# A change to a kernel

A Trainium2 kernel in raw Bass. Each change is traced through the code before it is run; then its result is given, and at the end why.

## The inputs

From the reference program:

~~~python
kernel_name = 'mk_adaln_d1_jaxref_r4_29dfa2'
~~~

The reference program's inputs, by name, type and shape:

~~~text
L0_attn_x: float32 [2, 2048, 256]
L0_attn_Wq: float32 [256, 1024]
L0_attn_bq: float32 [1024]
L0_attn_Wk: float32 [256, 1024]
L0_attn_bk: float32 [1024]
L0_attn_Wv: float32 [256, 1024]
L0_attn_bv: float32 [1024]
L0_attn_Wo: float32 [1024, 256]
L0_attn_bo: float32 [256]
L0_ffn_wqkv: float32 [2, 256, 1536]
L0_ffn_q_scale: float32 [2, 64]
L0_ffn_k_scale: float32 [2, 64]
L0_ffn_wo: float32 [2, 512, 256]
L0_ffn_ln_g: float32 [2, 256]
L0_ffn_ln_b: float32 [2, 256]
L0_ffn_w1: float32 [2, 256, 1364]
L0_ffn_b1: float32 [2, 1364]
L0_ffn_w2: float32 [2, 682, 256]
L0_ffn_b2: float32 [2, 256]
L0_c: float32 [2, 256]
L0_wmod: float32 [256, 1536]
~~~

## The kernel

This version passes the check below. Parts that the changes do not touch are left out, as marked.

~~~python
from contextlib import ExitStack
import numpy as np
import concourse.bass as bass
from concourse import mybir
F32 = mybir.dt.float32
F32R = mybir.dt.float32r
BF16 = mybir.dt.bfloat16
ALU = mybir.AluOpType
ACT = mybir.ActivationFunctionType
AX_X = mybir.AxisListType.X
P = 128
B, N, D = 2, 2048, 256
HALVES = D // P
T = 512
CHUNKS = N // T
EPS = 1e-5
HEADS, DH = 16, 64
PAIRS = HEADS // 2
KT = N // P
CP = CHUNKS // 2
STEPS = CP * KT
PRING = 4
# ... lines 23 to 28 left out
QK_ITEMS, V_ITEMS = CHUNKS, 4
# ... lines 30 to 32 left out
RING_MAX = KT * CHUNKS
TURN_PLACES = (2, 1)
RING_PAIR = 2 * (RING_MAX + CP) + sum(TURN_PLACES) + V_ITEMS + WO_ITEMS
ALL_PAIRS = B * PAIRS
COUPLES = RING_MAX // 2
# ... lines 38 to 41 left out
LAYERS, LHEADS, WIN = 2, 8, 128
INNER = LHEADS * DH
LPAIRS = LHEADS // 2
WINDOWS = N // WIN
# ... lines 46 to 48 left out
SLOTS = 4
# ... lines 50 to 60 left out
def shape_constants():
    f = np.float32
    eye = np.eye(P, dtype=f)
    half = np.arange(0, DH, 2, dtype=f)
# ... lines 65 to 82 left out
def adaln_block(nc, x, Wq, bq, Wk, bk, Wv, bv, Wo, bo, wqkv, q_scale, k_scale, wo, ln_g, ln_b, w1, b1, w2, b2,
            c_in, wmod, eye, rot, masks, out):
    ctx = ExitStack()
    with ctx, nc.allow_non_contiguous_dma(reason="small per-feature vectors, a feature a partition"):
        def sb(name, shape, dt=F32, at=ctx):
            return at.enter_context(nc.sbuf_tensor(name, shape, dt))
        def sem(name):
            return ctx.enter_context(nc.semaphore(name))
# ... lines 91 to 110 left out
        h_next = sb("h_next", [P, KT, D], at=turned)
        turned.close()
        wqkv_h = [sb(f"w{n}_h", [P, HALVES, T], F32R) for n in "qkv"]
        qk_sq = sb("qk_sq", [P, 2 * INNER])
        early = ExitStack()
        x_last = sb("x_last", [P, 4, D], at=early)
        early.close()
# ... lines 118 to 138 stand in the diff
        x_tail = sb("x_tail", [P, 12, D], at=att)
        st_sum = sb("st_sum", [P, KT], at=att)
        st_neg = sb("st_neg", [P, B, KT], at=att)
        st_ssq = sb("st_ssq", [P, B, KT], at=att)
        st_var = sb("st_var", [P, B, KT], at=att)
        st_rs = sb("st_rs", [P, B, KT], at=att)
        squares = [sb("squares", [P, 2, D], at=att), o_raw[0][:].rearrange("p (t d) -> p t d", d=D)]
# ... lines 146 to 202 left out
        psum = ctx.enter_context(nc.psum_tensor("psum", [P, 8, T], F32))
        QK_B, V_B, OL_B, NORM_AT = 4, 6, 7, 2
        S_BANK, O_BANK, M_BANK = 0, 4, 5
        id_in, c_raw, wm_in, bo_in = sem("id_in"), sem("c_raw"), sem("wm_in"), sem("bo_in")
        x0_in, x1_in = [sem(f"x0_in{q}") for q in range(QUADS)], sem("x1_in")
        sum_ok, neg_ok, sq_ok, var_ok, rs_ok, h0_ok = (sem(n) for n in ("sum_ok", "neg_ok", "sq_ok", "var_ok", "rs_ok", "h0_ok"))
        neg1_ok, sq1_ok, var1_ok, rs1_ok, h1_ok = (sem(n) for n in ("neg1_ok", "sq1_ok", "var1_ok", "rs1_ok", "h1_ok"))
        ht_full, ht_dve, ht_act = sem("ht_full"), sem("ht_dve"), sem("ht_act")
        vv_full, vv_ok, bo_full, gabo_ok, xt_full, xt_ok = (sem(n) for n in ("vv_full", "vv_ok", "bo_full", "gabo_ok", "xt_full", "xt_ok"))
        pm_full, pm_free, pm_turn, pm_neg = sem("pm_full"), sem("pm_free"), sem("pm_turn"), sem("pm_neg")
        cst = sem("cst")
        su_a, su_p, su_d = sem("su_a"), sem("su_p"), sem("su_d")
        bar = sem("bar")
        bar_left = sem("bar_left")
        ln_mu, ln_c, ln_sq, ln_var, ln_sd, ln_done = (sem("ln_" + s) for s in ("mu", "c", "sq", "var", "sd", "done"))
        ln_r = sem("ln_r")
        x_summed, sq_summed = sem("x_summed"), sem("sq_summed")
# ... lines 220 to 225 stand in the diff
        o_free, oT_ready = sem("o_free"), sem("oT_ready")
        mx_red, mrow = sem("mx_red"), sem("mrow")
        rcp_ok = sem("rcp_ok")
        ot_full, ot_tok = sem("ot_full"), sem("ot_tok")
        stored = [sem(f"stored{i}") for i in range(4)]
        mask_f_view = lp[:, 0:MASKS, :]
        tok_out = [lpT[:, i].rearrange("p s n -> p (s n)") for i in range(4)]
        lw_in, l1_in, msk_in, msk_ok = sem("lw_in"), sem("l1_in"), sem("msk_in"), sem("msk_ok")
        rot_ok, zp_ok = sem("rot_ok"), sem("zp_ok")
        hc_ok, qk_full, vl_full, sq_done, ss_done, rn_done = (sem(n) for n in ("hc_ok", "qk_full", "vl_full", "sq_done", "ss_done", "rn_done"))
        ru_done, rot_done, qkT_full, qkT_read, vl_read, pc_done = (sem(n) for n in ("ru_done", "rot_done", "qkT_full", "qkT_read", "vl_read", "pc_done"))
        ls_full, lneg_done, lexp_done, lrcp_done, lp_done = (sem(n) for n in ("ls_full", "lneg_done", "lexp_done", "lrcp_done", "lp_done"))
        lpT_full, lpT_read, ol_full, ol_read, lo_full, lo_read = (sem(n) for n in ("lpT_full", "lpT_read", "ol_full", "ol_read", "lo_full", "lo_read"))
        ag_full, gelu_done, ug_done, y_read = (sem(n) for n in ("ag_full", "gelu_done", "ug_done", "y_read"))
        hc_hi, wa_hi, wa_lo = sem("hc_hi"), sem("wa_hi"), sem("wa_lo")
        w_hi, w_lo, hn_hi, ug_hi, ug_lo, down_done = (sem(n) for n in ("w_hi", "w_lo", "hn_hi", "ug_hi", "ug_lo", "down_done"))
        fin_ok = sem("fin_ok")
# ... lines 243 to 245 left out
        GROUPS = STEPS // 2
        SUM0_GROUP = (KT + 5) // 2
        def max_places(outs):
            weight = [4] * (GROUPS - 1) + [0]
            weight[0] = 1
# ... lines 251 to 257 stand in the diff
            last = which == LAST
            maxima, projects = not (last and hh), not last
            outs = () if which == FIRST or hh else range(1, 1 + WO_ITEMS // 2)
            turns = range(TURN_GROUP, TURN_GROUP + TWINS) if which == BRIDGE and hh == 0 else ()
            placed = max_places([*outs, *turns])
            order = [("scores", 0), ("scores", 1)]
# ... lines 264 to 279 stand in the diff
                    if projects:
                        order += [("proj_qk", i) for i in range(QK_ITEMS)]
                order += [("values", 2 * g), ("values", 2 * g + 1)]
                if g == SUM0_GROUP:
                    order.append(("sum", 0))
            if projects and hh == 1:
                order += [("proj_v", i) for i in range(V_ITEMS)]
            order.append(("sum", 1))
            if last and hh:
                order += [("out", j) for j in range(WO_ITEMS)]
            return order
        def places(kind, j, hh):
            if kind == "turn":
# ... lines 293 to 299 stand in the diff
                rows = []
                for kind, j in head_order(which, hh):
                    rows.append((kind, j, r))
                    r += places(kind, j, hh)
                plans.append(rows)
            assert RING_PAIR % RING == 0 and BRIDGE_PLACES % RING == 0
            assert which == LAST or r == RING_PAIR + (BRIDGE_PLACES if which == BRIDGE else 0)
            return plans
        PLAN = [pair_plan(which) for which in (FIRST, MIDDLE, BRIDGE, LAST)]
# ... lines 309 to 314 stand in the diff
            return p * RING_PAIR + (BRIDGE_PLACES if behind else 0)
        ASIDE = {}
        for n, item in enumerate([("qk", i) for i in range(QK_ITEMS)] + [("v", i) for i in range(V_ITEMS)]
                                 + [("bo", i) for i in range(4)] + [("x", k) for k in range(2 * TWINS)]):
            ASIDE.setdefault(1 + n, []).append(item)
# ... lines 320 to 324 left out
        def phase_end(eng, phase):
            eng.drain().then_inc(bar, 1)
            eng.wait_ge(bar, 5 * (phase + 1))
            eng.sem_inc(bar_left, 1)
# ... lines 329 to 334 left out
        def sum_mean(pe, n, done):
            pe.wait_ge(ln_c, n + 1)
            pe.wait_ge(x_summed, done)
            pe.matmul(psum[:, 0, :], ones_ln[:], x_sum[:], start=True, stop=True).then_inc(ln_mu, 1)
        def sum_variance(pe, n, par, done):
            pe.wait_ge(sq_summed, done)
# ... lines 341 to 432 left out
        def weight_part(k, w1, w2):
# ... lines 434 to 436 left out
            lo, hi, size = W2_PARTS[k - len(W1_PARTS)]
# ... lines 438 to 442 left out
        def _(sp):
# ... lines 444 to 446 left out
            sp.dma_start(wmod_sb, wmod.rearrange("(h p) n -> p h n", p=P)).then_inc(wm_in, 16)
            for q in range(QUADS):
# ... lines 449 to 458 stand in the diff
            def load_wv(hp):
# ... lines 460 to 467 stand in the diff
            def free_head(p, hh):
                sp.wait_ge(pj_dup, head_index(p, hh) * QK_ITEMS + QK_ITEMS)
# ... lines 470 to 475 stand in the diff
                    else:
                        sp.wait_ge(ring_full, OFF_RING + rb + VALUES_READ)
# ... lines 478 to 481 left out
                if which != FIRST:
                    sp.wait_ge(ring_full, OFF_RING + rb + place(which, 0, "out") + 1)
# ... lines 484 to 489 stand in the diff
            load_wv(0)
            sp.dma_start(bo_t[:], bo.rearrange("(m p) -> p m", p=P)).then_inc(bo_in, 16)
            sp.dma_start(bv_t[:], bv.rearrange("(m p) -> p m", p=P)).then_inc(bo_in, 16)
# ... lines 493 to 499 stand in the diff
            with sp.Fori(1, PAIRS - 1) as hp:
                pair(hp, False, hp, hp + 1, MIDDLE)
            pair(PAIRS - 1, False, PAIRS - 1, 0, BRIDGE)
            pair(PAIRS, True, 0, 1, MIDDLE)
# ... lines 504 to 510 stand in the diff
            def load_attention(l):
                at_l = slice(l, l + 1) if isinstance(l, int) else bass.ds(l, 1)
# ... lines 513 to 516 left out
                for j, v in ((0, q_scale), (2, k_scale)):
                    row = v[at_l, :]
                    sp.dma_start(scales[:, j, :], row.broadcast_to([P, DH])).then_inc(lw_in, 16)
                    for o in range(2):
                        sp.dma_start(scales[:, j + 1, o * 32:(o + 1) * 32], row[:, (1 - o) * 32:(2 - o) * 32].broadcast_to([P, 32])).then_inc(lw_in, 16)
            def load_mlp(l):
                at_l = slice(l, l + 1)
                for h in range(HALVES):
                    src = w1[at_l, h * P:(h + 1) * P, :].rearrange("o p (j n) -> (o p) j n", j=2)
                    plain = HID - TWIN
                    for lo, hi, at in ((0, plain, 0), (plain, HID, 2 * plain)):
                        sp.dma_start(w1_l[:, h, at:at + 2 * (hi - lo)].rearrange("p (j n) -> p j n", j=2), src[:, :, lo:hi]).then_inc(l1_in, 16)
# ... lines 529 to 533 left out
                for dst, src in ((vec_g, ln_g), (vec_b, ln_b), (vec_b2, b2)):
                    sp.dma_start(dst[:], src[at_l, :].rearrange("o (h p) -> p (o h)", p=P)).then_inc(l1_in, 16)
                for j in range(2):
                    sp.dma_start(vec_b1[:, j, 0:FULL_TILES], b1[at_l, j * HID:j * HID + full].rearrange("o (k p) -> p (o k)", p=P)).then_inc(l1_in, 16)
                    for t in range(FULL_TILES, HT):
                        o, size = HID_TILES[t]
                        lo = gate_row(t) * j
                        sp.dma_start(vec_b1[lo:lo + size, j, t:t + 1], b1[at_l, j * HID + o:j * HID + o + size].rearrange("o p -> p o")).then_inc(l1_in, 16)
# ... lines 542 to 549 left out
            for t in range(B * KT):
                sp.wait_ge(ot_tok, t + 1)
                sp.dma_start(out[t // KT, t % KT * P:(t % KT + 1) * P, :], tok_out[t % 4]).then_inc(stored[t % 4], 16)
            for i in range(4):
                sp.wait_ge(stored[i], B * (4 * KT))
            sp.sem_inc(bar_left, 1)
            phase_end(sp, PH_STORE)
        @block.gpsimd
        def _(pool):
            pool.memset(ones_ln[:], 1.0 / D)
            pool.memset(ones[:], 1.0)
            pool.memset(epst[:], EPS)
# ... lines 562 to 569 stand in the diff
                at = slice(4 * q, 4 * q + 4)
                pool.tensor_tensor(st_rs[:, b, at], st_var[:, b, at], minus_half[:, 0:1].broadcast_to([P, 4]), ALU.pow).then_inc((rs_ok, rs1_ok)[b], 1)
            for q in range(QUADS):
                pool.wait_ge(var_ok, q + 1)
                inverse_deviation(0, q)
            for q in range(QUADS):
                at = slice(4 * q, 4 * q + 4)
                pool.wait_ge(sq1_ok, 4 * (q + 1))
                pool.tensor_scalar(st_var[:, 1, at], st_ssq[:, 1, at], 1.0 / D, EPS, ALU.mult, ALU.add).then_inc(var1_ok, 1)
# ... lines 579 to 585 left out
            def head_sums(G):
                for cp in range(CP):
                    for i, kt in enumerate(POOL_SEQ):
                        n = G * (CP * POOL_OPS) + OFF_POOL + cp * POOL_OPS + i
                        pool.wait_ge(pool_sum, n)
                        if kt == JOIN:
                            pool.wait_ge(dve_sum, G * (CP * DVE_OPS) + OFF_DVE + (cp + 1) * DVE_OPS)
                            pool.tensor_tensor(acc_p[cp][:], acc_p[cp][:], acc_d[cp][:], ALU.add).then_inc(pool_sum, 1)
                            continue
                        pool.wait_ge(exp_done, G * STEPS + cp * KT + kt + 1)
# ... lines 596 to 602 left out
            for l in range(LAYERS):
# ... lines 604 to 622 left out
                def pool_window(b, i, r):
                    n, left, part = n0 + b * WINDOWS + i * SLOTS + r, windows_left(b, i, r), split_part(b, i, r)
# ... lines 625 to 638 left out
                def shifted_sum(c):
                    pool.wait_ge(ln_mu, MLP_N[l] + c)
                    lo, hi = (xf[:, h, columns(c // CHUNKS, c % CHUNKS * T, T, shifted=h)] for h in range(HALVES))
# ... lines 642 to 657 left out
        def _(act):
            act.wait_ge(c_raw, 16 * HALVES)
            act.activation(csil[:], csil[:], ACT.Silu).then_inc(su_a, 1)
            for s, n in ((ln_sd, 1), (qkT_read, 1), (vl_read, 1), (lpT_read, ITEMS)):
                act.sem_inc(s, n)
            def centred_squares(b, q):
                for t in range(4):
# ... lines 665 to 667 left out
                    act.activation(squares[b][:, i % 2, :], x_quads[b][q][:, t, :], ACT.Square, bias=st_neg[:, b, i:i + 1], accum_out=st_ssq[:, b, i:i + 1]).then_inc((sq_ok, sq1_ok)[b], 1)
            def next_means(q):
                if q == 0:
                    act.wait_ge(x1_in, 16 * QUADS)
                for t in range(4):
# ... lines 673 to 675 left out
                    act.activation(copies[:, i % 2, :], x_quads[1][q][:, t, :], ACT.Copy, scale=-1.0 / D, accum_out=st_neg[:, 1, i:i + 1]).then_inc(neg1_ok, 1)
            def next_squares(q):
                act.wait_ge(neg1_ok, 4 * (q + 1))
# ... lines 679 to 691 stand in the diff
                for h in range(HALVES):
                    op = act.activation(xT[:, b, h, i * D:(i + 1) * D], psum[:, 1 + k % 3, h * D:(h + 1) * D], ACT.Identity, bias=gabo[:, b, h:h + 1])
# ... lines 694 to 698 left out
            for q in range(QUADS):
                act.wait_ge(ht_full, HALVES * q + 2)
                act.activation(hT[:, 1, q * T:(q + 1) * T], psum[:, HALVES * (q % 2) + 1, :], ACT.Identity, bias=mod[:, 1, 0:1], scale=mod[:, 3, 0:1]).then_inc(ht_act, 1)
            project(0, 0, 4)
            project(1, 1)
            for i in range(V_ITEMS):
                act.wait_ge(vv_full, i + 1)
                act.activation(vv[:, i * V_TILES:(i + 1) * V_TILES, :], psum[:, i, :].rearrange("p (t d) -> p t d", d=P), ACT.Copy).then_inc(vv_ok, 1)
# ... lines 707 to 709 left out
            act.wait_ge(gabo_ok, B)
# ... lines 711 to 714 left out
            def read_out(G, cp):
                act.wait_ge(pv_done, G * STEPS + OFF_S + (cp + 1) * KT)
                act.wait_ge(oT_ready, G * CP + cp + 1)
                act.activation(o_raw[cp][:], psum[:, O_BANK, :], ACT.Copy).then_inc(o_free, 1)
            def exps(G):
                for t in range(STEPS):
                    act.wait_ge(s_full, G * STEPS + t + 1)
                    act.wait_ge(pv_done, G * STEPS + OFF_S + t - PRING + 1)
                    cp, kt = divmod(t - PRING, KT)
# ... lines 724 to 743 left out
            for l in range(LAYERS):
# ... lines 745 to 761 left out
                def exp_item(n, it):
                    act.wait_ge(lneg_done, n * ITEMS + it + 1)
                    for h in range(IH):
                        hh = it * IH + h
                        op = act.activation(lp[:, hh, :], psum[:, 2 * it + h // 2, (h % 2) * 2 * WIN:(h % 2 + 1) * 2 * WIN], ACT.Exp,
                                            bias=lneg[:, hh:hh + 1], scale=1.0, accum_out=lsum[:, hh:hh + 1])
# ... lines 768 to 794 left out
                def act_window(b, i, r):
                    n, left, part = n0 + b * WINDOWS + i * SLOTS + r, windows_left(b, i, r), split_part(b, i, r)
# ... lines 797 to 841 left out
        def _(dve):
# ... lines 843 to 872 left out
            dve.tensor_copy(mod[:], psum[:, 0, 0:12 * B].rearrange("p (j b) -> p j b", b=B)).then_inc(su_d, 1)
            dve.wait_ge(su_d, 1)
            for j0 in (2, 8):
                dve.tensor_scalar(mod[:, j0:j0 + 2, :], mod[:, j0:j0 + 2, :], 1.0, None, ALU.add).then_inc(su_d, 1)
            dve.wait_ge(su_d, 3)
            for q in range(QUADS):
                dve.wait_ge(ht_full, HALVES * q + 1)
                dve.tensor_scalar(hT[:, 0, q * T:(q + 1) * T], psum[:, HALVES * (q % 2), :], mod[:, 2, 0:1], mod[:, 0, 0:1], ALU.mult, ALU.add).then_inc(ht_dve, 1)
# ... lines 881 to 884 left out
            dve.tensor_scalar(gsize[:], gsize[:], 0.25, None, ALU.max).then_inc(su_d, 1)
            dve.wait_ge(su_d, 6)
# ... lines 887 to 898 stand in the diff
                dve.wait_ge(su_d, 8)
                for b in range(B):
                    dve.tensor_tensor(gabo[:, b, :], mod[:, 4:6, b:b + 1].rearrange("p k o -> p (k o)"), bo_all[:], ALU.mult).then_inc(gabo_ok, 1)
            for i in range(QK_ITEMS):
# ... lines 903 to 919 stand in the diff
                return psum[:, M_BANK + i % RING, :]
# ... lines 921 to 935 stand in the diff
                for h in range(HALVES):
                    op = dve.tensor_scalar(hT[:, h, i * D:(i + 1) * D], ps[:, h * D:(h + 1) * D], mod[:, 2 + h, 1:2], mod[:, h, 1:2], ALU.mult, ALU.add)
                op.then_inc(ring_free, count)
            def add_sum(G, cp, j):
                kt = SUM_DVE[j]
                dve.wait_ge(exp_done, G * STEPS + cp * KT + kt + 1)
                if j:
                    dve.wait_ge(dve_sum, G * (CP * DVE_OPS) + OFF_DVE + cp * DVE_OPS + j)
                    dve.tensor_tensor(acc_d[cp][:], acc_d[cp][:], prob[kt % PRING][:], ALU.add).then_inc(dve_sum, 1)
                else:
                    dve.tensor_copy(acc_d[cp][:], prob[kt % PRING][:]).then_inc(dve_sum, 1)
            def normalise(G, rb, i, hh, cp):
                ps = ring_wait(rb, i)
                dve.reciprocal(ps, ps).then_inc(rcp_ok, 1)
                dve.wait_ge(rcp_ok, G * CP + cp + 1)
                dve.wait_ge(o_free, G * CP + cp + 2)
# ... lines 952 to 955 left out
                op.then_inc(ring_free, 1)
                dve.wait_ge(ring_free, OFF_RING + RING + rb + i + 1)
                dve.sem_inc(oT_ready, 1)
            def out_tile(b, rb, i, j):
                ps = ring_wait(rb, i)
                c, m = divmod(j, HALVES)
                xs = xT[:, b, m, c * T:(c + 1) * T]
                dve.scalar_tensor_tensor(xs, ps, mod[:, 4 + m, b:b + 1], xs, ALU.mult, ALU.add).then_inc(ring_free, 1)
            def pair(p, behind, b, which):
                rb = ring_base(p, behind)
                for hh in range(2):
# ... lines 967 to 975 stand in the diff
                            next_hidden(rb, r, j, places(kind, j, hh))
                        elif kind == "values":
                            cp, kt = divmod(j, KT)
                            if kt in SUM_DVE:
                                add_sum(G, cp, SUM_DVE.index(kt))
                        elif kind == "sum":
# ... lines 982 to 1006 left out
            for l in range(LAYERS):
# ... lines 1008 to 1014 left out
                def rotate_start(n, w):
# ... lines 1016 to 1024 left out
                    for a in range(2):
                        dve.tensor_tensor(u[:, a], qk[:, a], tab[:, a, 0:1, :].broadcast_to([P, LHEADS, DH]), ALU.mult)
                        for o in range(2):
                            dst, src = slice(o * 32, (o + 1) * 32), slice((1 - o) * 32, (2 - o) * 32)
# ... lines 1029 to 1067 left out
                def residual(n, at):
                    b, w = at
                    dve.wait_ge(lo_full, n + 1)
                    cols = columns(b, w * WIN, WIN)
                    dve.tensor_tensor(xf[:, :, cols], xf[:, :, cols], psum[:, OL_B, 0:HALVES * WIN].rearrange("p (h n) -> p h n", n=WIN), ALU.add).then_inc(lo_read, 1)
                def dve_window(b, i, r):
                    n, left = n0 + b * WINDOWS + i * SLOTS + r, windows_left(b, i, r)
# ... lines 1075 to 1148 left out
        def _(pe):
# ... lines 1150 to 1156 left out
            pe.sem_inc(ring_full, OFF_RING + WO_ITEMS)
            pe.sem_inc(pv_done, OFF_S)
            pe.sem_inc(ln_var, 2)
            pe.sem_inc(down_done, 3)
# ... lines 1161 to 1180 left out
                pe.wait_ge(ht_dve, q + 1)
            def ring_slot(rb, r):
                pe.wait_ge(ring_free, OFF_RING + rb + r + 1)
# ... lines 1184 to 1192 stand in the diff
                for t in range(V_TILES):
                    tt = i * V_TILES + t
                    for h in range(HALVES):
                        mm = pe.matmul(ps[:, t * P:(t + 1) * P], hT[:, h, tt * P:(tt + 1) * P], wv_p[:, h, :],
                                       start=(h == 0), stop=(h == HALVES - 1))
                return mm
            def proj_v(rb, r, i, use):
                ps = ring_slot(rb, r)
# ... lines 1201 to 1211 stand in the diff
                pe.transpose(ps[0:KT, 0:P], mx1[:], identf[:]).then_inc(ring_full, count)
            def turn_next(rb, r, i, count):
                ring_slot(rb, r)
                if i == 0:
                    pe.wait_ge(h1_ok, QUADS)
                turn_twin(M_BANK + r % RING, twin(h_quads[1], i)).then_inc(ring_full, count)
            def projected(G, items):
                pe.wait_ge(pj_dup, G * QK_ITEMS + items)
                pe.wait_ge(pj_dve, G * QK_ITEMS + items)
            def scores(G, s, t):
                cp, kt = divmod(t, KT)
# ... lines 1223 to 1233 stand in the diff
                if s == 0 and t == 0 and which != FIRST:
                    pe.wait_ge(ring_free, OFF_RING + RING + rb + VALUES_READ)
                pe.wait_ge(exp_done, G * STEPS + t + 1)
                if kt == 0:
                    pe.wait_ge(o_free, G * CP + cp + 1)
                for j in range(2):
                    mm = pe.matmul(psum[j * DH:(j + 1) * DH, O_BANK, :], vv[:, kt, s * DH:(s + 1) * DH],
                                   prob[t % PRING][:, j * T:(j + 1) * T], start=(kt == 0), stop=(kt == KT - 1))
                mm.then_inc(pv_done, 1)
            def sums(G, rb, r, cp):
                ps = ring_slot(rb, r)
                pe.wait_ge(pool_sum, G * (CP * POOL_OPS) + OFF_POOL + (cp + 1) * POOL_OPS)
                for j in range(2):
                    mm = pe.matmul(ps[j * DH:(j + 1) * DH], ones[:], acc_p[cp][:, j * T:(j + 1) * T], start=True, stop=True)
                mm.then_inc(ring_full, 1)
            def out_tile(G, rb, r, j, use):
                c, m = divmod(j, HALVES)
                ps = ring_slot(rb, r)
                if j == 0:
                    pe.wait_ge(wo_in, 16 * use)
                    pe.wait_ge(oT_ready, G * CP + CP + CP)
                pe.matmul(ps, wo_p[:, m * P:(m + 1) * P], oT[:, c * T:(c + 1) * T], start=True, stop=True).then_inc(ring_full, 1)
            def pair(p, behind, which):
                rb = ring_base(p, behind)
# ... lines 1258 to 1271 stand in the diff
                            sums(G, rb, r, j)
                        elif kind == "turn":
                            turn(G + 1, rb, r, TURN_PLACES[hh])
                        elif kind == "turn_h":
                            turn_next(rb, r, j, places(kind, j, hh))
                        elif kind == "proj_qk":
                            if j % 2 == 0:
                                pe.wait_ge(exp_done, G * STEPS + STEPS - 1 + j // 2)
                            if j == 0 and which == BRIDGE and hh == 0:
                                pe.wait_ge(ring_free, OFF_RING + RING + rb + place(BRIDGE, 0, "turn_h") + 2)
                            proj_qk(G + 2, s, j, p + 2)
                        elif kind == "proj_v":
                            proj_v(rb, r, j, p + 2)
                        elif kind == "out":
                            if tail:
                                out_tile(G, rb, r, j, p + 1)
                            else:
                                out_tile(G - 1, rb, r, j, p)
# ... lines 1290 to 1300 stand in the diff
                projected(1, i + 1)
                values_product(psum[:, i, :], i).then_inc(vv_full, 1)
            def out_bias(part):
                m, half = divmod(part, 2)
# ... lines 1305 to 1329 left out
            for k in range(COUPLES):
                first_maxima(k)
                for kind, j in ASIDE.get(k, ()):
                    if kind == "qk":
                        proj_qk(1, 1, j, 1)
                    elif kind == "v":
                        first_values(j)
                    elif kind == "bo":
                        out_bias(j)
                    elif kind == "x":
# ... lines 1340 to 1346 stand in the diff
            pair(0, False, FIRST)
            for p in range(1, PAIRS - 1):
                pair(p, False, MIDDLE)
            pair(PAIRS - 1, False, BRIDGE)
            for p in range(PAIRS, ALL_PAIRS - 1):
# ... lines 1352 to 1356 left out
            for l in range(LAYERS):
# ... lines 1358 to 1436 left out
                def pe_window(b, i, r):
                    n, left = n0 + b * WINDOWS + i * SLOTS + r, windows_left(b, i, r)
# ... lines 1439 to 1478 left out
                def down(m, t):
# ... lines 1480 to 1483 left out
                    for h in range(HALVES):
                        cols = slice(h * P, (h + 1) * P)
# ... lines 1486 to 1537 left out
~~~

## The check

Each version is built for the chip and then run in the instruction-level simulator with its race detector on. The run must end, and the outputs must be finite and agree with the reference within bounds. A version can fail by a data race, a semaphore race, a deadlock, NaN or inf, wrong values, a read of memory that it has not written, or a refusal by the build. The simulator fills memory that was never written with NaN and refuses most reads of bytes that still belong to an earlier tile.

## Change 1, to the kernel above

~~~diff
--- before.py
+++ after.py
@@ -118,21 +118,23 @@
         lnr = [sb(f"lnr{i}", [P, T]) for i in range(2)]
         att = ExitStack()
         hT = sb("hT", [P, HALVES, N], at=att)
-        qhh = [sb(f"qhh{s}", [P, N], F32R, at=att) for s in range(2)]
-        qlm = [sb(f"qlm{s}", [DH + 1, N], F32R, at=att) for s in range(2)]
-        klh = [sb(f"klh{s}", [P, N], F32R, at=att) for s in range(2)]
-        kh1 = [sb(f"kh1{s}", [DH + 1, N], F32R, at=att) for s in range(2)]
+        qh = [sb(f"qh{s}", [P, N // 2], F32R, at=att) for s in range(2)]
+        ql = [sb(f"ql{s}", [P, N // 2], F32R, at=att) for s in range(2)]
+        kh = [sb(f"kh{s}", [P, N], F32R, at=att) for s in range(2)]
+        kl = [sb(f"kl{s}", [P, N], F32R, at=att) for s in range(2)]
+        nm = [sb(f"nm{s}", [P, N // 2], F32R, at=att) for s in range(2)]
+        one = sb("one", [P, P], F32R, at=att)
         vv = sb("vv", [P, KT, P], at=att)
-        wqk_h = [sb(f"wqk{s}", [P, HALVES, P], at=att) for s in range(2)]
+        wqk_h = [sb(f"wqk{s}", [P, HALVES, 3 * DH], at=att) for s in range(2)]
         wv_p = sb("wv_p", [P, HALVES, P], at=att)
-        bqk_h = [sb(f"bqk{s}", [P, 1], at=att) for s in range(2)]
+        bqk_h = [sb(f"bqk{s}", [P, 2], at=att) for s in range(2)]
         wo_p = sb("wo_p", [P, D], at=att)
         prob = [sb(f"prob{i}", [P, 2 * T], at=att) for i in range(PRING)]
         acc_p = [sb(f"accp{i}", [P, 2 * T], at=att) for i in range(CP)]
         acc_d = [sb(f"accd{i}", [P, 2 * T], at=att) for i in range(CP)]
         o_raw = [sb(f"o_raw{i}", [P, T], at=att) for i in range(CP)]
         oT = sb("oT", [P, N], at=att)
-        mx4 = sb("mx4", [P, KT, CHUNKS], at=att)
+        mx4 = sb("mx4", [P, 2, KT // 2, CHUNKS], at=att)
         mx1 = sb("mx1", [P, KT], at=att)
         nmx = sb("nmx", [KT, P], F32R, at=att)
         wmod_sb = hT[:, :, 0:6 * D]
@@ -220,6 +222,7 @@
         w_in = [sem(f"w_in{s}") for s in range(2)]
         wo_in, wv_in = sem("wo_in"), sem("wv_in")
         pj_full, pj_hi, pj_dup, pj_dve = sem("pj_full"), sem("pj_hi"), sem("pj_dup"), sem("pj_dve")
+        kl_in = [sem(f"kl_in{s}") for s in range(2)]
         ring_full, ring_free = sem("ring_full"), sem("ring_free")
         s_full, exp_done, pv_done = sem("s_full"), sem("exp_done"), sem("pv_done")
         pool_sum, dve_sum = sem("pool_sum"), sem("dve_sum")
@@ -251,7 +254,7 @@
             weight[SUM0_GROUP + 1:SUM0_GROUP + 3] = [0, 2]
             for g in outs:
                 weight[g] = 3
-            return [-(-RING_MAX * sum(weight[:g + 1]) // sum(weight)) for g in range(GROUPS)]
+            return [-(-COUPLES * sum(weight[:g + 1]) // sum(weight)) for g in range(GROUPS)]
         FIRST, MIDDLE, BRIDGE, LAST = 0, 1, 2, 3
         TURN_GROUP = 1 + WO_ITEMS // 2
         def head_order(which, hh):
@@ -264,16 +267,16 @@
             for g in range(GROUPS):
                 upto = placed[g] if maxima else 0
                 done = (placed[g - 1] if g else 0) if maxima else 0
-                tiles = [("max", j) for j in range(done, upto)]
+                couples = [("max", k) for k in range(done, upto)]
+                head = couples[:-1][:1]
+                middle = couples[1:-1]
+                tail = couples[-1:]
                 if g in outs:
-                    tiles += [("out", 2 * (g - 1)), ("out", 2 * (g - 1) + 1)]
+                    tail += [("out", 2 * (g - 1)), ("out", 2 * (g - 1) + 1)]
                 if g in turns:
-                    tiles.append(("turn_h", g - TURN_GROUP))
-                n = len(tiles)
-                cut0 = (n + 1) // 3
-                cut1 = cut0 + n // 3
+                    tail.append(("turn_h", g - TURN_GROUP))
                 if g + 1 < GROUPS:
-                    order += tiles[:cut0] + [("scores", 2 * g + 2)] + tiles[cut0:cut1] + [("scores", 2 * g + 3)] + tiles[cut1:]
+                    order += head + [("scores", 2 * g + 2)] + middle + [("scores", 2 * g + 3)] + tail
                 else:
                     if maxima:
                         order.append(("turn", 0))
@@ -293,7 +296,9 @@
                 return TURN_PLACES[hh]
             if kind == "turn_h":
                 return 2 if j == TWINS - 1 else 1
-            return int(kind in ("max", "sum", "out", "proj_v"))
+            if kind == "max":
+                return 2
+            return int(kind in ("sum", "out", "proj_v"))
         def pair_plan(which):
             plans, r = [], WO_ITEMS if which == FIRST else 0
             for hh in range(2):
@@ -309,6 +314,10 @@
         VALUES_READ = -1
         def place(which, hh, kind):
             return [r for k, _, r in PLAN[which][hh] if k == kind][-1]
+        def half(e):
+            return slice(e * DH, (e + 1) * DH)
+        def couple_columns(i):
+            return slice(i // 2 * T, (i // 2 + 1) * T)
         def head_index(p, hh):
             return p * 2 + hh
         def ring_base(p, behind):
@@ -449,10 +458,11 @@
                 sp.dma_start(x_quads[0][q], x[0, q * T:(q + 1) * T, :].rearrange("(t p) d -> p t d", p=P)).then_inc(x0_in[q], 16)
             def load_head(hexpr, s):
                 cols = slice(hexpr * DH, hexpr * DH + DH) if isinstance(hexpr, int) else bass.ds(hexpr * DH, DH)
-                for w, lo in ((Wq, 0), (Wk, DH)):
-                    sp.dma_start(wqk_h[s][:, :, lo:lo + DH], w[:, cols].rearrange("(h p) n -> p h n", p=P)).then_inc(w_in[s], 16)
-                sp.dma_start(bqk_h[s][0:DH, :], bq[cols].rearrange("(p o) -> p o", o=1)).then_inc(w_in[s], 16)
-                sp.dma_start(bqk_h[s][DH:P, :], bk[cols].rearrange("(p o) -> p o", o=1)).then_inc(w_in[s], 16)
+                for i, w in enumerate((Wq, Wk, Wq)):
+                    sp.dma_start(wqk_h[s][:, :, i * DH:(i + 1) * DH], w[:, cols].rearrange("(h p) n -> p h n", p=P)).then_inc(w_in[s], 16)
+                for e in range(2):
+                    sp.dma_start(bqk_h[s][half(e), e:e + 1], bq[cols].rearrange("(p o) -> p o", o=1)).then_inc(w_in[s], 16)
+                    sp.dma_start(bqk_h[s][half(1 - e), e:e + 1], bk[cols].rearrange("(p o) -> p o", o=1)).then_inc(w_in[s], 16)
             def load_wo(hp):
                 rows = slice(hp * P, hp * P + P) if isinstance(hp, int) else bass.ds(hp * P, P)
                 sp.dma_start(wo_p[:], Wo[rows, :]).then_inc(wo_in, 16)
@@ -460,8 +470,14 @@
                 cols = slice(hp * P, hp * P + P) if isinstance(hp, int) else bass.ds(hp * P, P)
                 sp.dma_start(wv_p[:], Wv[:, cols].rearrange("(h p) n -> p h n", p=P)).then_inc(wv_in, 16)
             def store_max(s):
-                sp.dma_start(qlm[s][DH:DH + 1, :].bitcast(F32).rearrange("o (t p) -> o t p", p=P),
-                             nmx[:].bitcast(F32)).then_inc(mrow, 16)
+                for e in range(2):
+                    sp.dma_start(nm[s][e * DH:e * DH + 1, :].bitcast(F32).rearrange("o (t p) -> o t p", p=P),
+                                 nmx[e * (KT // 2):(e + 1) * (KT // 2), :].bitcast(F32)).then_inc(mrow, 16)
+            def double_low(G, s):
+                sp.wait_ge(pj_dve, G * QK_ITEMS + QK_ITEMS)
+                for e in range(2):
+                    to, src = (kl[s][half(o), :].bitcast(F32).rearrange("p (c e n) -> p c e n", e=2, n=T)[:, :, e, :] for o in (e, 1 - e))
+                    sp.dma_start(to, src).then_inc(kl_in[s], 16)
             def store_turned(rb, at, s):
                 sp.wait_ge(ring_free, OFF_RING + RING + rb + at + 1)
                 store_max(s)
@@ -470,6 +486,7 @@
                 sp.wait_ge(pj_dve, head_index(p, hh) * QK_ITEMS + QK_ITEMS)
             def pair(p, behind, hp, following, which):
                 rb = ring_base(p, behind)
+                double_low(head_index(p, 1), 1)
                 if which != LAST:
                     if which == FIRST:
                         sp.wait_ge(vv_full, V_ITEMS)
@@ -484,6 +501,7 @@
                 load_wo(hp)
                 store_turned(rb, place(which, 0, "turn"), 1)
                 if which != LAST:
+                    double_low(head_index(p + 1, 0), 0)
                     store_turned(rb, place(which, 1, "turn"), 0)
             load_head(0, 0)
             load_head(1, 1)
@@ -493,7 +511,9 @@
             sp.dma_start(wo_all, Wo.rearrange("(k p) n -> p k n", p=P)).then_inc(bo_in, 16)
             for q in range(QUADS):
                 sp.dma_start(x_quads[1][q], x[1, q * T:(q + 1) * T, :].rearrange("(t p) d -> p t d", p=P)).then_inc(x1_in, 16)
-            sp.sem_inc(mrow, 16)
+            sp.sem_inc(mrow, 32)
+            double_low(0, 0)
+            sp.wait_ge(cst, 3)
             sp.wait_ge(pm_neg, 1)
             store_max(0)
             pair(0, False, 0, 1, FIRST)
@@ -504,7 +524,9 @@
             with sp.Fori(1, PAIRS - 1) as hp:
                 pair(hp + PAIRS, True, hp, hp + 1, MIDDLE)
             pair(ALL_PAIRS - 1, True, PAIRS - 1, None, LAST)
-            sp.wait_ge(mrow, 16 + 16 * HEADS * B)
+            sp.wait_ge(mrow, 32 + 32 * HEADS * B)
+            for s in range(2):
+                sp.wait_ge(kl_in[s], 32 * ALL_PAIRS)
             sp.sem_inc(bar_left, 1)
             phase_end(sp, PH_ATT)
             sp.dma_start(mask_f_view, masks).then_inc(msk_in, 16)
@@ -562,8 +584,12 @@
             pool.memset(minus_half[:], -0.5).then_inc(cst, 1)
             pool.wait_ge(cst, 1)
             for s in range(2):
-                pool.memset(kh1[s][DH:DH + 1, :].bitcast(F32), 1.0).then_inc(cst, 1)
-            pool.wait_ge(cst, 3)
+                pool.memset(nm[s][:].bitcast(F32), 0.0).then_inc(cst, 1)
+            pool.memset(one[:].bitcast(F32), 0.0).then_inc(cst, 1)
+            pool.wait_ge(cst, 4)
+            for e in range(2):
+                pool.memset(one[e * DH:e * DH + 1, :].bitcast(F32), 1.0).then_inc(cst, 1)
+            pool.wait_ge(cst, 6)
             pool.sem_inc(pool_sum, OFF_POOL)
             pool.sem_inc(ug_lo, 2)
             def inverse_deviation(b, q):
@@ -679,13 +705,14 @@
                 centred_squares(1, q)
             def project(G, s, bank=S_BANK):
                 for i in range(QK_ITEMS):
-                    cols = slice(i * T, (i + 1) * T)
+                    e, cols = i % 2, slice(i * T, (i + 1) * T)
+                    q, k = half(e), half(1 - e)
                     ps = psum[:, bank + i, :]
                     act.wait_ge(pj_full, G * QK_ITEMS + i + 1)
-                    act.activation(qhh[s][0:DH, cols], ps[0:DH], ACT.Identity, bias=bqk_h[s][0:DH, 0:1])
-                    act.activation(klh[s][DH:P, cols], ps[DH:P], ACT.Identity, bias=bqk_h[s][DH:P, 0:1]).then_inc(pj_hi, 1)
+                    act.activation(qh[s][q, couple_columns(i)], ps[q], ACT.Identity, bias=bqk_h[s][q, e:e + 1])
+                    act.activation(kh[s][k, cols], ps[k], ACT.Identity, bias=bqk_h[s][k, e:e + 1]).then_inc(pj_hi, 1)
                     act.wait_ge(pj_hi, G * QK_ITEMS + i + 1)
-                    act.activation(qhh[s][DH:P, cols], qhh[s][0:DH, cols], ACT.Copy).then_inc(pj_dup, 1)
+                    act.activation(kh[s][q, cols], kh[s][k, cols], ACT.Copy).then_inc(pj_dup, 1)
             def read_input(k):
                 act.wait_ge(xt_full, k + 1)
                 b, i = divmod(k, TWINS)
@@ -887,12 +914,12 @@
             dve.scalar_tensor_tensor(gview, gsign[:], -1.0, gsize[:], ALU.add, ALU.mult).then_inc(su_d, 1)
             dve.wait_ge(su_d, 7)
             def proj_qk(G, s, i, bank=S_BANK):
-                cols = slice(i * T, (i + 1) * T)
+                e, cols, pair_cols = i % 2, slice(i * T, (i + 1) * T), couple_columns(i)
+                q, k = half(e), half(1 - e)
                 ps = psum[:, bank + i, :]
                 dve.wait_ge(pj_hi, G * QK_ITEMS + i + 1)
-                dve.tensor_copy(kh1[s][0:DH, cols], klh[s][DH:P, cols])
-                dve.scalar_tensor_tensor(qlm[s][0:DH, cols], ps[0:DH], bqk_h[s][0:DH, 0:1], qhh[s][0:DH, cols], ALU.add, ALU.subtract)
-                dve.scalar_tensor_tensor(klh[s][0:DH, cols], ps[DH:P], bqk_h[s][DH:P, 0:1], klh[s][DH:P, cols], ALU.add, ALU.subtract).then_inc(pj_dve, 1)
+                dve.scalar_tensor_tensor(ql[s][q, pair_cols], ps[q], bqk_h[s][q, e:e + 1], qh[s][q, pair_cols], ALU.add, ALU.subtract)
+                dve.scalar_tensor_tensor(kl[s][k, cols], ps[k], bqk_h[s][k, e:e + 1], kh[s][k, cols], ALU.add, ALU.subtract).then_inc(pj_dve, 1)
             def out_bias():
                 dve.wait_ge(bo_full, 1)
                 dve.tensor_tensor(bo_all[:], psum[:, 0, 0:HALVES], bo_t[:], ALU.add).then_inc(su_d, 1)
@@ -903,17 +930,17 @@
                 proj_qk(0, 0, i, 4)
             for k in range(COUPLES):
                 dve.wait_ge(pm_full, k + 1)
-                qt, c = divmod(2 * k, CHUNKS)
+                qt, c = divmod(k, CHUNKS)
                 at = 4 + 2 * (k % 2)
-                dve.tensor_reduce(mx4[:, qt, c:c + 2], psum[:, at:at + 2, :], AX_X, ALU.max).then_inc(pm_free, 1)
+                dve.tensor_reduce(mx4[:, :, qt, c], psum[:, at:at + 2, :], AX_X, ALU.max).then_inc(pm_free, 1)
                 if k in P1_READ:
                     proj_qk(1, 1, P1_READ.index(k))
                 if k == BO_READ:
                     out_bias()
             dve.wait_ge(pm_free, COUPLES)
-            dve.tensor_reduce(mx1[:], mx4[:], AX_X, ALU.max).then_inc(mx_red, 1)
+            dve.tensor_reduce(mx1[:].rearrange("p (e t) -> p e t", e=2), mx4[:], AX_X, ALU.max).then_inc(mx_red, 1)
             dve.wait_ge(pm_turn, 1)
-            dve.wait_ge(mrow, 16)
+            dve.wait_ge(mrow, 32)
             dve.tensor_scalar(nmx[:], psum[0:KT, 4, 0:P], -1.0, None, ALU.mult).then_inc(pm_neg, 1)
             def ring_wait(rb, i):
                 dve.wait_ge(ring_full, OFF_RING + rb + i + 1)
@@ -921,15 +948,17 @@
             def proj_v(rb, r, i):
                 ps = ring_wait(rb, r)
                 dve.tensor_copy(vv[:, i * V_TILES:(i + 1) * V_TILES, :], ps.rearrange("p (t d) -> p t d", d=P)).then_inc(ring_free, 1)
-            def max_tile(rb, i, j):
-                ps = ring_wait(rb, i)
-                dve.tensor_reduce(mx4[:, j // CHUNKS, j % CHUNKS:j % CHUNKS + 1], ps, AX_X, ALU.max).then_inc(ring_free, 1)
+            def max_couple(rb, r, k):
+                qt, c = divmod(k, CHUNKS)
+                for e in range(2):
+                    ps = ring_wait(rb, r + e)
+                    dve.tensor_reduce(mx4[:, e, qt, c:c + 1], ps, AX_X, ALU.max).then_inc(ring_free, 1)
             def max_all(rb, r):
                 dve.wait_ge(ring_free, OFF_RING + RING + rb + r)
-                dve.tensor_reduce(mx1[:], mx4[:], AX_X, ALU.max).then_inc(mx_red, 1)
+                dve.tensor_reduce(mx1[:].rearrange("p (e t) -> p e t", e=2), mx4[:], AX_X, ALU.max).then_inc(mx_red, 1)
             def max_neg(G, rb, r, count):
                 ps = ring_wait(rb, r)
-                dve.wait_ge(mrow, G * 16 + 16)
+                dve.wait_ge(mrow, G * 32 + 32)
                 dve.tensor_scalar(nmx[:], ps[0:KT, 0:P], -1.0, None, ALU.mult).then_inc(ring_free, count)
             def next_hidden(rb, r, i, count):
                 ps = ring_wait(rb, r)
@@ -967,9 +996,9 @@
                     G, s = head_index(p, hh), hh
                     for kind, j, r in PLAN[which][hh]:
                         if kind == "max":
-                            max_tile(rb, r, j)
-                            if j == RING_MAX - 1:
-                                max_all(rb, r + 1)
+                            max_couple(rb, r, j)
+                            if j == COUPLES - 1:
+                                max_all(rb, r + 2)
                         elif kind == "turn":
                             max_neg(G + 1, rb, r, TURN_PLACES[hh])
                         elif kind == "turn_h":
@@ -1184,9 +1213,10 @@
                 return psum[:, M_BANK + r % RING, :]
             def proj_qk(G, s, i, use, bank=S_BANK):
                 if i == 0:
-                    pe.wait_ge(w_in[s], 64 * use)
+                    pe.wait_ge(w_in[s], 112 * use)
+                e = i % 2
                 for h in range(HALVES):
-                    mm = pe.matmul(psum[:, bank + i, :], wqk_h[s][:, h, :], hT[:, h, i * T:(i + 1) * T],
+                    mm = pe.matmul(psum[:, bank + i, :], wqk_h[s][:, h, e * DH:e * DH + P], hT[:, h, i * T:(i + 1) * T],
                                    start=(h == 0), stop=(h == HALVES - 1))
                 mm.then_inc(pj_full, 1)
             def values_product(ps, i):
@@ -1201,11 +1231,13 @@
                 if i == 0:
                     pe.wait_ge(wv_in, 16 * use)
                 values_product(ps, i).then_inc(ring_full, 1)
-            def max_tile(rb, r, s, j):
-                qt, c = divmod(j, CHUNKS)
-                ps = ring_slot(rb, r)
-                pe.matmul(ps, qhh[s][:, qt * P:(qt + 1) * P], klh[s][:, c * T:(c + 1) * T],
-                          start=True, stop=True).then_inc(ring_full, 1)
+            def couple_product(banks, s, k):
+                qt, c = divmod(k, CHUNKS)
+                for e in range(2):
+                    mm = pe.matmul(banks[e], qh[s][half(e), qt * P:(qt + 1) * P], kh[s][half(e), c * T:(c + 1) * T], start=True, stop=True)
+                return mm
+            def max_couple(rb, r, s, k):
+                couple_product([ring_slot(rb, r + e) for e in range(2)], s, k).then_inc(ring_full, 2)
             def turn(G, rb, r, count):
                 ps = ring_slot(rb, r)
                 pe.wait_ge(mx_red, G + 1)
@@ -1223,11 +1255,12 @@
                 if t >= 2:
                     pe.wait_ge(exp_done, G * STEPS + t - 1)
                 keys = slice(kt * P, (kt + 1) * P)
-                for j in range(2):
-                    cols = slice((2 * cp + j) * T, (2 * cp + j + 1) * T)
-                    ps = psum[:, S_BANK + 2 * (t % 2) + j, :]
-                    pe.matmul(ps, klh[s][:, keys], qhh[s][:, cols], start=True, stop=False)
-                    mm = pe.matmul(ps, kh1[s][:, keys], qlm[s][:, cols], start=False, stop=True)
+                cols = slice(cp * T, (cp + 1) * T)
+                parts = ((one[:], nm[s]), (kh[s][:, keys], qh[s]), (kl[s][:, keys], qh[s]), (kh[s][:, keys], ql[s]))
+                for n, (left, right) in enumerate(parts):
+                    for e in range(2):
+                        mm = pe.matmul(psum[:, S_BANK + 2 * (t % 2) + e, :], left[half(e)], right[half(e), cols],
+                                       start=(n == 0), stop=(n == len(parts) - 1))
                 mm.then_inc(s_full, 1)
             def values(G, rb, s, t, which):
                 cp, kt = divmod(t, KT)
@@ -1258,14 +1291,15 @@
                 for hh in range(2):
                     G, s = head_index(p, hh), hh
                     tail = which == LAST and hh == 1
-                    pe.wait_ge(mrow, G * 16 + 32)
+                    pe.wait_ge(mrow, G * 32 + 64)
+                    pe.wait_ge(kl_in[s], p * 32 + 32)
                     for kind, j, r in PLAN[which][hh]:
                         if kind == "scores":
                             if j < 2 and not tail:
                                 projected(G + 1, 2 * j + 2)
                             scores(G, s, j)
                         elif kind == "max":
-                            max_tile(rb, r, 1 - s, j)
+                            max_couple(rb, r, 1 - s, j)
                         elif kind == "values":
                             values(G, rb, s, j, which)
                         elif kind == "sum":
@@ -1290,11 +1324,7 @@
             def first_maxima(k):
                 if k >= 2:
                     pe.wait_ge(pm_free, k - 1)
-                qt, c = divmod(2 * k, CHUNKS)
-                for j in range(2):
-                    mm = pe.matmul(psum[:, 4 + 2 * (k % 2) + j, :], qhh[0][:, qt * P:(qt + 1) * P], klh[0][:, (c + j) * T:(c + j + 1) * T],
-                                   start=True, stop=True)
-                mm.then_inc(pm_full, 1)
+                couple_product([psum[:, 4 + 2 * (k % 2) + e, :] for e in range(2)], 0, k).then_inc(pm_full, 1)
             def first_values(i):
                 if i == 0:
                     pe.wait_ge(wv_in, 16)
@@ -1340,7 +1370,7 @@
                         turn_input(j)
             pe.wait_ge(mx_red, 1)
             pe.transpose(psum[0:KT, 4, 0:P], mx1[:], identf[:]).then_inc(pm_turn, 1)
-            pe.wait_ge(cst, 3)
+            pe.wait_ge(cst, 6)
             pe.wait_ge(gabo_ok, B)
             pe.wait_ge(xt_ok, 2 * TWINS)
             pe.sem_inc(bar_left, 1)
~~~

### Trace

**Step 1. Hunks in order.**
- Allocation: `qhh, qlm, klh, kh1` become `qh, ql, nm` ([P, 1024]), `kh, kl` ([P, 2048]) and `one`. `wqk` has 192 columns, `bqk` 2, and `mx4` is [P,2,8,4].
- Semaphores: `kl_in[2]` is new.
- Plan: maxima come in 32 couples of two places each, in head/middle/tail parts.
- Helpers `half`, `couple_columns`.
- SP: seven loads per head, two-part `store_max`, `double_low`, `mrow` doubled, waits on `cst` and `kl_in`.
- Pool: memsets of `nm` and `one`; `cst` reaches 6.
- ACT `project`, DVE `proj_qk`, maxima and `mrow` waits.
- PE: projection, couples, four-part scores, waits on `mrow`, `kl_in`, `cst`.

**Step 2. Space.** The old four pairs took 4 × 16 KiB = 64 KiB a partition. The new ones take 8 + 8 + 16 + 16 + 8 KiB plus 512 B = 56.5 KiB. `wqk` adds 1 KiB and `bqk` 8 B. The total shrinks, and tensors allocated before `att` do not move.

**Step 3. Does the projection put each half where its reader expects?** Weights lie as Wq|Wk|Wq. For i=0 the slice 0:128 gives q in partitions 0-63 and k in 64-127. For i=1 the slice 64:192 gives k in 0-63 and q in 64-127. The bias column e has bq in `half(e)` and bk in `half(1 - e)`, which matches. `qh[s][q, couple_columns(i)]` stores chunks 0, 2 in the lower half and 1, 3 in the upper, at columns 0 and 512. ACT writes `kh` in half 1-e, then after `act.wait_ge(pj_hi, ...)` copies it to half e, so both halves of all four chunks are filled. Seven DMAs add 7·16 = 112, which is `112 * use`.

**Step 4. DVE low parts.** `ql` is in the q half, and `kl` in half 1-e of chunk i. Inputs, bias and SBUF operand start in the same half, so no mismatched quadrants appear among SBUF inputs. One PSUM tensor input each. The removed `kh1` copy has no reader left; both its old users now read `kh`.

**Step 5. Is the other half of `kl` filled?** `double_low` with e=0 writes half 0 of chunks 0, 2 from half 1, where DVE wrote them. With e=1 it writes half 1 of chunks 1, 3 from half 0. Dim 0 alone steps partitions; the later dims stay in the row. It waits `pj_dve >= 4G+4`, so sources are written. PE waits `kl_in[s] >= 32p+32`. Run by hand: s=0 gets 32 before pair 0 and 32 in each pair except LAST, 16·32 = 512; s=1 gets 32 in each of 16 pairs, 512. The final wait `32 * ALL_PAIRS` is 512.

**Step 6. Can `double_low` overwrite `kl` under a reader?** Head G+2 uses the same s. Its projection follows all of head G's scores on PE, where matmuls complete in program order (the Trainium skill's TensorE page). Then pj_full, pj_hi, pj_dve and SP form a chain. The previous DMA on that s finished before PE's `kl_in` wait at head G, which is also before this chain. Closed for both DVE's and the DMA's writes.

**Step 7. Does SP block itself?** Pair p begins with `double_low(2p+1)`. That head was projected in pair p-1 with weights loaded earlier, or aside for p=0. Next come the loads, the store of the first turn, `double_low(2p+2)`, and the second store. Head 2p+2 is projected after the first turn and before the second, so SP's order follows PE's. At the start `sem_inc(mrow, 32)` precedes `double_low(0, 0)`, whose four items DVE supplies before its own mrow wait. No cycle.

**Step 8. `mrow` arithmetic.** Start 32, each head 32. Head G needs 32+32(G+1) = 32G+64. `max_neg` for G' needs earlier stores only, 32+32G'. The end is 32+32·32, as written. Two DMAs share it, but every wait asks for the full sum and later stores start only after it.

**Step 9. `nm` and `one` contents.** Pool increments cst: 1, nm0 2, nm1 3, one 4, two rows 5 and 6. SP's `wait_ge(cst, 3)` means both nm memsets are complete: a Q7 core starts its share of the next instruction only after its own share of this one, so the third completion implies the earlier ones. The rows of ones wait for 4. PE waits for 6 before scores. Rows 1-63 and 65-127 are zero in both, rows 0 and 64 carry one and the maximum, so no NaN enters.

**Step 10. Maxima indices.** k=0: qt 0, c 0; k=17: qt 4, c 1; k=31: qt 7, c 3. `mx4[:, e, qt, c]` holds all 2·8·4 values, and `mx1` index is 8e+qt. After the transpose, rows 8e..8e+7 go to `nm[s][64e]` in column order qt·128, the same columns as `qh`. Scores for cp read columns cp·512, thus chunk 2cp+e in bank 2(t%2)+e, the chunk `prob` had before. The maxima use high parts only; the same shift enters numerator and sum, so it cancels.

**Step 11. Row tiles in one bank?** The Trainium skill's PSUM page says two row tiles may not write one bank at once. Within scores e=0 always has the even bank and e=1 the odd. Couples use slots r and r+1. At r=0 e=1 takes bank 6; at r=2 e=0 takes bank 7 and e=1 bank 5, formerly e=0's. `ring_slot(rb, r + e)` waits for DVE's read of place 0, which follows completion. In `first_maxima` banks 4/6 stay e=0 and 5/7 e=1. Accumulation: n=0 starts each bank, three more add, banks disjoint.

**Step 12. Ring counts.** 32 couples × 2 = 64 = RING_MAX per head, so the asserted length holds. PE adds 2 with the last matmul; the first one completes earlier. DVE reads r, frees 1, reads r+1, frees 1. `max_all(rb, r + 2)` waits for exactly both. Lists: one couple gives only tail, two give head and tail, three or more are partitioned whole. The last group has weight 0, so no couple is lost there.

**Step 13. Could a couple deadlock the ring?** Slots r and r+1 need places r-3 and r-2 read, both earlier in DVE's plan. DVE before them waits at most for exps of a former group's scores, which PE has issued. Closed.

**Step 14. Operands and readiness.** The first reductions give [P,2] from [P,2,512] and [P,2,8] from [P,2,8,4], within the four-dim pattern. K=64 operands start at 0 or 64, legal tile rows. Couples for G+1 follow scores 0 and 1, which call `projected(G + 1, 2)` and `(…, 4)`, and pj_dup covers both `kh` halves. The guard before the first maxima of head 0 is in left-out lines. The local `half` in `out_bias` is confined to that function.

**Step 15. Weighing.** No fault was found. The riskiest access is the DMA into the second half of `kl`, closed by `pe.wait_ge(kl_in[s], p * 32 + 32)` and the pj_dve chain. Within the ring, the row-tiled couples are closed against each other by `ring_slot`. The version is expected to pass.

Verdict before the run: it passes the check (chance of passing: 80 in 100).

### Result

The version passed the check. It also gave the right result on a Trainium2 chip.

## Why change 1 passed

A near version failed with a semaphore race:

~~~text
SemaphoreRace: PE (I-19513) waits for semaphore $156 kl_in >= 32, which can be met by SP (I-84) (incremented it to 16), SP (I-85) (incremented it to 32) and also by SP (I-91) (incremented it to 48), SP (I-92) (incremented it to 64): on hardware the wait may pass after either.
~~~

From that version to this one:

~~~diff
--- before.py
+++ after.py
@@ -223,5 +223,5 @@
         wo_in, wv_in = sem("wo_in"), sem("wv_in")
         pj_full, pj_hi, pj_dup, pj_dve = sem("pj_full"), sem("pj_hi"), sem("pj_dup"), sem("pj_dve")
-        kl_in = sem("kl_in")
+        kl_in = [sem(f"kl_in{s}") for s in range(2)]
         ring_full, ring_free = sem("ring_full"), sem("ring_free")
         s_full, exp_done, pv_done = sem("s_full"), sem("exp_done"), sem("pv_done")
@@ -478,5 +478,5 @@
                 for e in range(2):
                     to, src = (kl[s][half(o), :].bitcast(F32).rearrange("p (c e n) -> p c e n", e=2, n=T)[:, :, e, :] for o in (e, 1 - e))
-                    sp.dma_start(to, src).then_inc(kl_in, 16)
+                    sp.dma_start(to, src).then_inc(kl_in[s], 16)
             def store_turned(rb, at, s):
                 sp.wait_ge(ring_free, OFF_RING + RING + rb + at + 1)
@@ -526,5 +526,6 @@
             pair(ALL_PAIRS - 1, True, PAIRS - 1, None, LAST)
             sp.wait_ge(mrow, 32 + 32 * HEADS * B)
-            sp.wait_ge(kl_in, 32 * HEADS * B)
+            for s in range(2):
+                sp.wait_ge(kl_in[s], 32 * ALL_PAIRS)
             sp.sem_inc(bar_left, 1)
             phase_end(sp, PH_ATT)
@@ -1292,5 +1293,5 @@
                     tail = which == LAST and hh == 1
                     pe.wait_ge(mrow, G * 32 + 64)
-                    pe.wait_ge(kl_in, G * 32 + 32)
+                    pe.wait_ge(kl_in[s], p * 32 + 32)
                     for kind, j, r in PLAN[which][hh]:
                         if kind == "scores":
~~~

The easiest place to break was the completion count of the new DMAs into `kl`. Each `double_low` issues two DMAs of 16. SP issues `double_low(0, 0)` and then, at the top of `pair`, `double_low(head_index(p, 1), 1)`. It waits for that head's `pj_dve`, but neither for PE's wait on head 0 nor for head 0's DMAs to land.

With a single `kl_in`, PE's `kl_in >= 32` could be met by I-84 and I-85, or partly by I-91 and I-92. Those are likely the DMAs of heads 0 and 1, and the message prints their values as 16, 32, 48 and 64. The Trainium skill's DMA page gives the rule: two DMAs in flight on one semaphore can fill each other's count, so the wait passes before the first data has landed.

`sem(f"kl_in{s}")`, `.then_inc(kl_in[s], 16)` and `pe.wait_ge(kl_in[s], p * 32 + 32)` separate the two slots. The next DMAs of the same slot belong to head G+2. Their `pj_dve` wait needs `proj_qk(G + 2, s, j, p + 2)`, which PE issues after its `kl_in[s]` wait for head G. So every increment that meets a wait is the one meant. The last counts, 32 · 16 = 512 for each slot, agree with `32 * ALL_PAIRS`.

The trace in hindsight. The forecast was right. Steps 5 and 6 decided it: the counts per slot, and the chain from PE through `pj_dve` to SP. That chain also orders the increments, but the trace used it only for overwritten data. Step 8 asked the shared-count question for `mrow` alone.

Step 4, "both its old users now read `kh`", is false: `kh1` had one printed reader, the matmul with `qlm`. Its keys now come from `kh` and its row of ones from `one`.

Step 13, DVE "waits at most for exps", is false: `normalise` before later couples also waits for `ring_full`, `rcp_ok` and `o_free`.

Steps 11 and 13 rest on a ring of three, whose definition is left out. Step 14 left the first-maxima guard open; the result settles it, and the ring doubt too.

To carry over. When a change adds DMAs that fill two alternating buffers, check for every wait whether the other buffer's DMAs can already be in flight on the same semaphore. With one semaphore per buffer, check that the next DMA on it is ordered after the previous wait, or after the increments that this wait counted.
